# A change to a kernel

A Trainium2 kernel in raw Bass for eight cores. Each change is traced through the code before it is run; then its result is given, and at the end why.

## The inputs

From the reference program:

~~~python
kernel_name = 'mk_seq_postln_d1_jaxref_1024_cd1a77'
~~~

The reference program's inputs, by name, type and shape, before any split over the cores:

~~~text
L0_attn_x: float32 [16, 2048, 1024]
L0_attn_w_qkv: float32 [1024, 3072]
L0_attn_w_out: float32 [2048, 1024]
L0_attn_alpha: float32 [16]
L0_attn_beta: float32 [16]
L0_ffn_w_gate: int32 [3072, 1024]
L0_ffn_w_up: int32 [3072, 1024]
L0_ffn_w_down: int32 [1024, 3072]
~~~

## The kernel

This version passes the check below. Parts that the changes do not touch are left out, as marked.

~~~python
import numpy as np
import ml_dtypes
from contextlib import ExitStack
import concourse.bass as bass
import concourse.mybir as mybir
from concourse.bass_utils import run_bass_kernel_spmd
F32 = mybir.dt.float32
BF16 = mybir.dt.bfloat16
I32 = mybir.dt.int32
AF = mybir.ActivationFunctionType
OP = mybir.AluOpType
NCORE = 8
SEQ = 2
T = 2048
DM = 1024
NH = 16
ST = 512
NST = T // ST
NCH = ST // 128
NJ = DM // 128
NU = 3072 // 128
NCK = NU // 2
NPR = NJ // 2
NSG = SEQ * NST
NR = 6
W_STEPS = 2 * NJ
N_STEPS = NU
NSTEP = NSG * (W_STEPS + N_STEPS)
S127_2 = float(np.float32(1.0) / (np.float32(127.0) * np.float32(127.0)))
INV_EPS = 1.0e6
CV = {
# ... lines 32 to 38 left out
PE_PRO = ("k0 q0 v0 k1 q1 den0.0 den0.1 v1 k2 q2 den1.0 den1.1 v2 k3 q3 den2.0 "
          "den2.1 v3 den3.0 den3.1 wp0.5")
PE_CY = ("k0 w0 v0 w1 q0 n0.0 den0.0 n0.1 den0.1 k1 n1.0 n1.1 v1 q1 "
# ... lines 42 to 44 left out
ACT_PRO = ("cq0 cq1 cq2 ek0 cq3 eq0 cq4 ek1 cq5 rc0.0 rc0.1 eq1 cq6 cq7 ek2 "
           "cq8 rc1.0 rc1.1 eq2 cq9 cq10 ek3 cq11 rc2.0 rc2.1 eq3 cwp0 "
           "cwp1 rc3.0 rc3.1 cwp2 cwp3 cwp4 cwp5")
ACT_CY = ("ek0 cwo6 cwo7 sqa0 eq0 sqa1 rc0.0 rc0.1 ek1 sqb0 eq1 sqb1 "
# ... lines 49 to 51 left out
DVE_PRO = ("kphi0 sk0.0 sk0.1 kv0 qphi0 sv0.0 sv0.1 stc0 kphi1 sk1.0 sk1.1 "
# ... lines 53 to 55 left out
DVE_CY = ("kphi0 sk0.0 sk0.1 z0.0 z0.1 z0.2 z0.3 kv0 sv0.0 sv0.1 z1.0 z1.1 "
          "nma0 z1.2 z1.3 nma1 qphi0 dr0.0 y0 dr0.1 stc0 nu0.0 nu0.1 y1 "
          "of0.0 r0.0 r0.1 r0.2 r0.3 of0.1 kphi1 sk1.0 sk1.1 r1.0 r1.1 nmb0 "
          "r1.2 r1.3 nmb1 kv1 sv1.0 sv1.1 qphi1 "
          "dr1.0 h0 dr1.1 h1 stc1 nu1.0 nu1.1 h2 of1.0 o0 o1 o2 o3 h3 of1.1 "
          "h4 kphi2 sk2.0 h5 sk2.1 kv2 sv2.0 h6 sv2.1 h7 qphi2 h8 dr2.0 "
          "dr2.1 h9 stc2 nu2.0 nu2.1 h10 of2.0 kphi3 h11 of2.1 sk3.0 h12 "
          "sk3.1 kv3 sv3.0 h13 sv3.1 h14 qphi3 h15 dr3.0 dr3.1 h16 stc3 "
          "nu3.0 nu3.1 h17 of3.0 h18 of3.1 h19 h20 h21 h22 h23")
FROM_NEXT = ("k", "v", "q", "den", "ek", "eq", "rc", "kphi", "sk", "kv", "sv",
             "qphi", "dr", "stc", "nu", "of", "cq", "cwp", "wp")
FROM_LAST = ("n", "r", "nmb", "sqb", "o")
def steps(pro, cyc):
    for cy in range(-1, NSG + 1):
        for tok in (pro if cy < 0 else cyc).split():
            kind = tok.rstrip("0123456789.")
            nums = tok[len(kind):].split(".")
            sg = cy
            if kind in FROM_NEXT:
                sg = cy + 1
            elif kind in FROM_LAST:
                sg = cy - 1
            if 0 <= sg < NSG:
                yield kind, sg, int(nums[0]), int(nums[-1])
def w_step(sg, h2, j):
    return (0 if sg == 0 else W_STEPS + 40 * (sg - 1)) + h2 * NJ + j
def n_step(sg, h2, m):
    return W_STEPS + 40 * sg + (W_STEPS if sg + 1 < NSG else 0) + h2 * NCK + m
def ring_source(n):
    if n < W_STEPS:
        return "w", 0, n // NJ, n % NJ
    sg, r = divmod(n - W_STEPS, 40)
    if sg + 1 < NSG:
        if r < W_STEPS:
            return "w", sg + 1, r // NJ, r % NJ
        r -= W_STEPS
    return "n", sg, r // NCK, r % NCK
def is_cast(n):
    return n < W_STEPS or 2 * W_STEPS <= n < 2 * W_STEPS + N_STEPS
def ring_loads(n):
    return sum(not is_cast(k) for k in range(n % NR, n + 1, NR))
def build_nc():
    nc = bass.Bass("TRN2", target_bir_lowering=False,
                   dynamic_dma_scratch_size=8192)
    x_in = nc.dram_tensor("x", [SEQ, T, DM], F32, kind="ExternalInput").ap()
    wq_in = nc.dram_tensor("wq", [12, 128, 2048], F32,
                           kind="ExternalInput").ap()
    wo_in = nc.dram_tensor("wo", [W_STEPS, 128, 1024], F32,
                           kind="ExternalInput").ap()
    wg_in = nc.dram_tensor("wg", [NCK, 128, 2048], I32,
                           kind="ExternalInput").ap()
    wu_in = nc.dram_tensor("wu", [NCK, 128, 2048], I32,
                           kind="ExternalInput").ap()
    wd_in = nc.dram_tensor("wd", [N_STEPS, 128, 1024], I32,
                           kind="ExternalInput").ap()
    ab_in = nc.dram_tensor("ab", [1, 2 * NH], F32, kind="ExternalInput").ap()
    cv_in = nc.dram_tensor("cv", [128, 8], F32, kind="ExternalInput").ap()
    bones_in = nc.dram_tensor("bones", [128, 128], BF16,
                              kind="ExternalInput").ap()
    ones1_in = nc.dram_tensor("ones1", [1, 128], F32, kind="ExternalInput").ap()
    out_d = nc.dram_tensor("out", [SEQ, T, DM], F32, kind="ExternalOutput").ap()
    wq_s = nc.dram_tensor("wq_s", [12, 128, 2048], BF16, kind="Internal").ap()
    wg_s = nc.dram_tensor("wg_s", [NCK, 128, 2048], BF16, kind="Internal").ap()
    wu_s = nc.dram_tensor("wu_s", [NCK, 128, 2048], BF16, kind="Internal").ap()
    wo_s = nc.dram_tensor("wo_s", [W_STEPS, 128, 1024], BF16,
                          kind="Internal").ap()
    wd_s = nc.dram_tensor("wd_s", [N_STEPS, 128, 1024], BF16,
                          kind="Internal").ap()
    xbf_d = nc.dram_tensor("xbf", [SEQ, T, DM], BF16, kind="Internal").ap()
    ctx = ExitStack()
    e = ctx.enter_context
    def sb(name, cols, dt, parts=128):
        return e(nc.sbuf_tensor(name, [parts, cols], dt))
# ... lines 129 to 136 left out
    wq_buf = sb("wq_buf", 3 * 2048, BF16)
    wg_buf = sb("wg_buf", 3 * 2048, BF16)
    wu_buf = sb("wu_buf", 3 * 2048, BF16)
    ring = sb("ring", NR * 1024, BF16)
    xbm = sb("xbm", NCH * DM, BF16)
    xT = sb("xT", NJ * ST, BF16)
    work = sb("work", NCH * DM, F32)
    ebuf = sb("ebuf", 1024, F32)
    kphi = sb("kphi", 1024, F32)
    kvb = sb("kvb", 1024, F32)
    qb = [sb(f"qb{i}", 1024, F32) for i in range(2)]
    runs = sb("runs", 8 * ST, F32)
    denr = [sb(f"denr{i}", 1024, BF16) for i in range(2)]
    denc = [sb(f"denc{i}", 1024, F32) for i in range(2)]
    concat = sb("concat", 2 * NJ * ST, BF16)
    y1T = sb("y1T", NJ * ST, BF16)
    y1b = [sb(f"y1b{i}", NCH * DM, BF16) for i in range(2)]
    sgb = [sb(f"sgb{i}", ST, BF16) for i in range(4)]
    hbuf = sb("hbuf", NU * ST, BF16)
    junk = sb("junk", DM, BF16)
    pst = sb("pst", 4 * 1024, I32)
    stat = sb("stat", 48, F32)
    for name, (idx, val) in CV.items():
        nc.const_aps.register(F32, val, cv_sb[:, idx:idx + 1])
    A_ps = e(nc.psum_tensor("A_ps", [128, 1024], F32))
    B_ps = e(nc.psum_tensor("B_ps", [128, 1024], F32))
    C_ps = e(nc.psum_tensor("C_ps", [128, 1024], F32))
    D_ps = e(nc.psum_tensor("D_ps", [128, 1024], F32))
    def bank(c):
        return (C_ps, D_ps)[c // 2][:, (c % 2) * 512:(c % 2) * 512 + 512]
    def sem(name):
        return e(nc.semaphore(name))
    s_const = sem("s_const")
    s_x0 = [sem(f"s_x0{i}") for i in range(NCH)]
    s_ast = [sem(f"s_ast{i}") for i in range(3)]
    s_pst = [sem(f"s_pst{i}") for i in range(4)]
    s_xbf = [sem(f"s_xbf{i}") for i in range(NSG)]
    s_xbm = sem("s_xbm")
    s_xt = sem("s_xt")
    s_yt = sem("s_yt")
    s_wq = [sem(f"s_wq{i}") for i in range(3)]
    s_wg = [sem(f"s_wg{i}") for i in range(3)]
    s_wu = [sem(f"s_wu{i}") for i in range(3)]
    s_ring = [sem(f"s_ring{i}") for i in range(NR)]
    s_out = sem("s_out")
    st_wq = [sem(f"st_wq{i}") for i in range(12)]
    st_wo = [sem(f"st_wo{i}") for i in range(8)]
    st_wg = [sem(f"st_wg{i}") for i in range(12)]
    st_wu = [sem(f"st_wu{i}") for i in range(12)]
    st_wd = [sem(f"st_wd{i}") for i in range(12)]
    p_bc = sem("p_bc")
    p_k = sem("p_k")
    p_v = sem("p_v")
    p_q = sem("p_q")
    p_den = sem("p_den")
    p_ring = sem("p_ring")
    p_g = sem("p_g")
    p_u = sem("p_u")
    g_cast = sem("g_cast")
    g_dr = sem("g_dr")
    g_nu = sem("g_nu")
# ... lines 198 to 222 left out
    v_nmb = sem("v_nmb")
    v_y1 = sem("v_y1")
    v_h = sem("v_h")
    v_r2 = sem("v_r2")
    v_o = sem("v_o")
    def cvap(name, parts=128):
        return cv_sb[0:parts, CV[name][0]:CV[name][0] + 1]
    def ast(i):
        return hbuf[:, i % 3 * 4096:i % 3 * 4096 + 4096].bitcast(F32)
    def x_t(sg):
        return xT if sg else y1T
    def two(ap):
        return ap.rearrange("p (o t) -> p o t", o=2)
    def q_twice(a, jj):
        return qb[a % 2][:, jj * 512:(jj + 1) * 512].rearrange(
            "p (o t) -> p o t", o=1).broadcast_to([128, 2, 512])
    def ks_runs(jj):
        return runs[:, jj * 2048 + 1024:jj * 2048 + 2048]
    def kv_runs(jj):
        return runs[:, jj * 2048:jj * 2048 + 1024]
    block = e(nc.Block())
    @block.sync
    def _(s):
        for dst, src in ((cv_sb, cv_in), (bones_sb, bones_in),
                         (ones1_sb, ones1_in), (ab_sb, ab_in)):
            s.dma_start(out=dst[:], in_=src).then_inc(s_const, 16)
        def stage_a(i):
            if i >= 3:
                s.wait_ge(a_cast, i - 2)
            for half in range(2):
                src = (wq_in[i][:, half * 1024:half * 1024 + 1024] if i < 12
                       else wo_in[2 * (i - 12) + half])
                s.dma_start(out=ast(i)[:, half * 1024:half * 1024 + 1024],
                            in_=src).then_inc(s_ast[i % 3], 16)
        def stage_p(n):
            if n >= 4:
                s.wait_ge(g_cast, n - 3)
            if n < 48:
                src = (wg_in, wu_in)[n // 2 % 2][n // 4][
                    :, n % 2 * 1024:n % 2 * 1024 + 1024]
            else:
                src = wd_in[n - 48]
            s.dma_start(out=pst[:, n % 4 * 1024:n % 4 * 1024 + 1024],
                        in_=src).then_inc(s_pst[n % 4], 16)
        def fill_a(i):
            s.wait_ge(a_cast, i + 1)
            if i < 12:
                t = i % 3
                s.dma_start(out=wq_s[i],
                            in_=wq_buf[:, t * 2048:(t + 1) * 2048]).then_inc(
                                st_wq[i], 16)
            else:
                n = 2 * (i - 12)
                s.dma_start(
                    out=wo_s[n:n + 2].rearrange("s p f -> p s f"),
                    in_=ring[:, n % NR * 1024:(n % NR + 2) * 1024].rearrange(
                        "p (s f) -> p s f", s=2)).then_inc(st_wo[n // 2], 16)
            if i + 3 < 20:
                stage_a(i + 3)
        def fill_gu(m):
            slot = m % 3
            for half, (buf, scratch, st) in enumerate((
                    (wg_buf, wg_s, st_wg), (wu_buf, wu_s, st_wu))):
                for a in range(2):
                    n = 4 * m + 2 * half + a
                    s.wait_ge(g_cast, n + 1)
                    stage_p(n + 4)
                s.dma_start(out=scratch[m],
                            in_=buf[:, slot * 2048:(slot + 1) * 2048]
                            ).then_inc(st[m], 16)
        def fill_d(i):
            n = n_step(0, 0, 0) + i
            s.wait_ge(g_cast, 48 + i + 1)
            if i + 4 < N_STEPS:
                stage_p(48 + i + 4)
            s.dma_start(out=wd_s[i],
                        in_=ring[:, n % NR * 1024:(n % NR + 1) * 1024]
                        ).then_inc(st_wd[i // 2], 16)
        def x_transpose(sg):
            sq, st = divmod(sg, NST)
            if sg:
                s.wait_ge(s_xbf[sg], 64)
            if sg > 1:
                s.wait_ge(p_q, 4 * sg)
            for c in range(NCH):
                r0 = st * ST + c * 128
                if sg == 0:
                    s.wait_ge(v_x0, c + 1)
                s.dma_start(
                    out=x_t(sg).ap().rearrange("p (j t) -> p j t", j=NJ)[
                        :, :, c * 128:(c + 1) * 128],
                    in_=(xbf_d[sq, r0:r0 + 128, :] if sg else
                         xbm[:, c * DM:(c + 1) * DM]).rearrange(
                        "p (j f) -> p j f", j=NJ),
                    transpose=True).then_inc(s_xt, 16)
        def y1_transpose(sg):
            for c in range(NCH):
                s.wait_ge(v_y1, sg * 4 + c + 1)
                if sg:
                    s.wait_ge(p_u, NU * sg)
                else:
                    s.wait_ge(p_q, NPR)
                s.dma_start(
                    out=y1T.ap().rearrange("p (j t) -> p j t", j=NJ)[
                        :, :, c * 128:(c + 1) * 128],
                    in_=y1b[sg % 2][:, c * DM:(c + 1) * DM].rearrange(
                        "p (j f) -> p j f", j=NJ),
                    transpose=True).then_inc(s_yt, 16)
        def load_xbm(sg):
            sq, st = divmod(sg, NST)
            s.wait_ge(s_xbf[sg], 64)
            s.wait_ge(v_z, 8 * sg)
            for c in range(NCH):
                r0 = st * ST + c * 128
                s.dma_start(out=xbm[:, c * DM:(c + 1) * DM],
                            in_=xbf_d[sq, r0:r0 + 128, :]).then_inc(s_xbm, 16)
        def after_wo(sg):
            y1_transpose(sg)
            if sg + 1 < NSG:
                load_xbm(sg + 1)
        def load_wq(idx, t):
            i = 3 * (idx % NPR) + t
            s.wait_ge(st_wq[i], 16)
            s.wait_ge((p_k, p_q, p_v)[t], idx)
            s.dma_start(out=wq_buf[:, t * 2048:(t + 1) * 2048],
                        in_=wq_s[i]).then_inc(s_wq[t], 16)
        def load_gu(M):
            if M < NCK:
                fill_gu(M)
                return
            m, slot = M % NCK, M % 3
            s.wait_ge(st_wg[m], 16)
            s.wait_ge(p_g, 2 * (M - 2))
            s.dma_start(out=wg_buf[:, slot * 2048:(slot + 1) * 2048],
                        in_=wg_s[m]).then_inc(s_wg[slot], 16)
            s.wait_ge(st_wu[m], 16)
            s.wait_ge(p_u, 2 * (M - 2))
            s.dma_start(out=wu_buf[:, slot * 2048:(slot + 1) * 2048],
                        in_=wu_s[m]).then_inc(s_wu[slot], 16)
        def load_ring(n):
            kind, sg, h2, i = ring_source(n)
            if sg == 0:
                if kind == "n":
                    fill_d(h2 * NCK + i)
                elif i % 2 == 1:
                    fill_a(12 + n // 2)
                return
            if kind == "w":
                i += h2 * NJ
                s.wait_ge(st_wo[i // 2], 16)
            else:
                i += h2 * NCK
                s.wait_ge(st_wd[i // 2], 32)
            s.wait_ge(p_ring, n - NR + 1)
            s.dma_start(out=ring[:, (n % NR) * 1024:(n % NR + 1) * 1024],
                        in_=(wo_s if kind == "w" else wd_s)[i]).then_inc(
                            s_ring[n % NR], 16)
        for c in range(NCH):
            s.dma_start(out=work[:, c * DM:(c + 1) * DM],
                        in_=x_in[0, c * 128:c * 128 + 128, :]).then_inc(
                            s_x0[c], 16)
        stage_a(0)
        x_transpose(0)
        stage_a(1)
        stage_a(2)
        for i in range(9):
            fill_a(i)
        x_transpose(1)
        for i in range(9, 13):
            fill_a(i)
        load_wq(NPR, 0)
        fill_a(13)
        load_wq(NPR, 1)
        load_wq(NPR, 2)
        for n in range(4):
            stage_p(n)
        for i in range(14, 18):
            fill_a(i)
        fill_gu(0)
        fill_gu(1)
        for kind, sg, a, b in steps("", PE_CY):
            if kind in ("k", "v", "q"):
                idx = sg * NPR + a
                if idx + 1 < NPR * NSG:
                    load_wq(idx + 1, "kqv".index(kind))
                if sg == 1 and kind == "q" and a == 0:
                    fill_gu(2)
                    after_wo(0)
                if kind == "q" and a == NPR - 1 and sg + 1 < NSG:
                    x_transpose(sg + 1)
            elif kind == "w":
                for j in range(6 if sg == 0 and a == 0 else 0, NJ):
                    if w_step(sg, a, j) + NR < NSTEP:
                        load_ring(w_step(sg, a, j) + NR)
            elif kind == "n":
                for m in range(6 * b, 6 * b + 6):
                    if n_step(sg, a, m) + NR < NSTEP:
                        load_ring(n_step(sg, a, m) + NR)
                if a == 0 and b == 0 and sg + 1 < NSG:
                    after_wo(sg + 1)
            elif kind == "g" and a % 2 == 1:
                M = sg * NCK + a // 2 + 3
                if M < NSG * NCK:
                    load_gu(M)
    @block.gpsimd
    def _(g):
        def cast_x(sg):
            sq, st = divmod(sg, NST)
            for c in range(NCH):
                r0 = st * ST + c * 128
                g.dma_start(out=xbf_d[sq, r0:r0 + 128, :],
                            in_=x_in[sq, r0:r0 + 128, :]).then_inc(
                                s_xbf[sg], 16)
        def cast(n, dst):
            g.wait_ge(s_pst[n % 4], 16 * (n // 4 + 1))
            g.tensor_copy(dst, pst[:, n % 4 * 1024:n % 4 * 1024 + 1024]
                          ).then_inc(g_cast, 1)
        def cast_gu(m):
            for half, (buf, used, st) in enumerate(((wg_buf, p_g, st_wg),
                                                    (wu_buf, p_u, st_wu))):
                if m >= 3:
                    g.wait_ge(used, 2 * (m - 2))
                    g.wait_ge(st[m - 3], 16)
                for a in range(2):
                    o = m % 3 * 2048 + a * 1024
                    cast(4 * m + 2 * half + a, buf[:, o:o + 1024])
        for pr in range(NPR):
            if pr == 1:
                cast_x(1)
            g.wait_ge(v_q, pr + 1)
            g.wait_ge(v_scan, 8 * pr + 4)
            for b in range(2):
                if pr:
                    g.wait_ge(p_den, 2 * pr - 1 + b)
                g.tensor_tensor(two(denr[b].ap()), q_twice(pr, b),
                                two(ks_runs(b)), OP.mult).then_inc(g_dr, 1)
            if pr + 1 < NPR:
                g.wait_ge(v_scan, 8 * (pr + 1))
                g.wait_ge(v_st, pr + 1)
                for b in range(2):
                    g.tensor_tensor(two(kv_runs(b)), q_twice(pr, b),
                                    two(kv_runs(b)), OP.mult).then_inc(g_nu, 1)
        for m in range(NCK):
            cast_gu(m)
            if m == 5:
                cast_x(2)
        for i in range(N_STEPS):
            n = n_step(0, 0, 0) + i
            g.wait_ge(p_ring, n - NR + 1)
            if i >= NR:
                g.wait_ge(st_wd[(i - NR) // 2], 32)
            cast(48 + i, ring[:, n % NR * 1024:(n % NR + 1) * 1024])
        cast_x(3)
        for sg in range(NSG):
            sq, st = divmod(sg, NST)
            for c in range(NCH):
                r0 = st * ST + c * 128
                g.wait_ge(v_o, 4 * sg + c + 1)
                g.dma_start(out=out_d[sq, r0:r0 + 128, :],
                            in_=work[:, c * DM:(c + 1) * DM]).then_inc(
                                s_out, 16)
            if sg + 4 < NSG:
                cast_x(sg + 4)
        g.wait_ge(s_out, 64 * NSG)
    @block.tensor
    def _(t):
        t.wait_ge(v_dec, 1)
        t.wait_ge(s_const, 64)
        t.matmul(A_ps[:, 0:2 * NH], ones1_sb[:], dtmp_sb[:], start=True,
                 stop=True).then_inc(p_bc, 1)
        def qkv_group(sg, slot, ps):
            for sub in range(2):
                woff = slot * 2048 + sub * 1024
                for ki in range(NJ):
                    m = t.matmul(
                        ps[:, sub * 512:sub * 512 + 512],
                        wq_buf[:, woff + ki * 128:woff + (ki + 1) * 128],
                        x_t(sg)[:, ki * ST:(ki + 1) * ST],
                        start=(ki == 0), stop=(ki == NJ - 1))
            return m
        def wq_ready(idx, slot):
            if idx < NPR:
                t.wait_ge(a_cast, 3 * idx + slot + 1)
            else:
                t.wait_ge(s_wq[slot], 16 * (idx - 3))
        def ring_ready(n):
            if n < W_STEPS:
                t.wait_ge(a_cast, 12 + n // 2 + 1)
            elif is_cast(n):
                t.wait_ge(g_cast, 48 + n - 2 * W_STEPS + 1)
            else:
                t.wait_ge(s_ring[n % NR], 16 * ring_loads(n))
        def unit(wbuf, U, ps):
            woff = (U // 2 % 3) * 2048 + U % 2 * 1024
            for ki in range(NJ):
                m = t.matmul(
                    ps[:, U % 2 * 512:U % 2 * 512 + 512],
                    wbuf[:, woff + ki * 128:woff + (ki + 1) * 128],
                    y1T[:, ki * ST:(ki + 1) * ST],
                    start=(ki == 0), stop=(ki == NJ - 1))
            return m
        n_kv = n_den = 0
        for kind, sg, a, b in steps(PE_PRO, PE_CY):
            idx = sg * NPR + a
            if kind == "k":
                if a == 0:
                    t.wait_ge(s_xt, 64 * (sg + 1))
                if idx == 0:
                    t.wait_ge(v_dc, 1)
                else:
                    t.wait_ge(a_q, idx)
                wq_ready(idx, 0)
# ... lines 535 to 547 left out
            elif kind == "den":
                if sg == 0:
                    t.wait_ge(g_dr, 2 * idx + b + 1)
                else:
                    t.wait_ge(v_dr, 2 * (idx - NPR) + b + 1)
                t.wait_ge(v_kv, n_kv)
# ... lines 554 to 562 left out
            elif kind in ("w", "wp"):
                h2, js = a, range(NJ)
                if kind == "wp":
                    h2, js = 0, range(a, b + 1)
                elif sg == 0 and a == 0:
                    js = range(6, NJ)
                for j in js:
                    n = w_step(sg, h2, j)
                    ring_ready(n)
                    if h2 == 0:
                        t.wait_ge(v_of, 8 * sg + j + 1)
                    for dec in range(2):
                        kt = dec * NJ + j
                        for c in range(NCH):
                            if j == 0 and dec == 0:
                                if h2 == 1:
                                    t.wait_ge(v_z, 8 * sg + c + 1)
                                elif sg and c == 0:
                                    t.wait_ge(a_sil, NU * sg)
                                elif sg and c == 2:
                                    t.wait_ge(v_h, NU * sg)
                            m = t.matmul(
                                bank(c),
                                concat[:, kt * ST + c * 128:
                                       kt * ST + (c + 1) * 128],
                                ring[:, (n % NR) * 1024 + dec * 512:
                                     (n % NR) * 1024 + dec * 512 + 512],
                                start=(j == 0 and dec == 0),
                                stop=(j == NJ - 1 and dec == 1))
                    m.then_inc(p_ring, 1)
            elif kind == "n":
                for k in range(6 * b, 6 * b + 6):
                    n = n_step(sg, a, k)
                    ring_ready(n)
                    for half in range(2):
                        kt = 2 * k + half
                        for c in range(NCH):
                            if kt == 0:
                                if a == 1:
                                    t.wait_ge(v_r2, 8 * sg + c + 1)
                                elif sg + 1 < NSG:
                                    t.wait_ge(v_z, 8 * (sg + 1) + 4 + c + 1)
                                elif c == 0:
                                    t.wait_ge(v_h, NU * NSG)
                            m = t.matmul(
                                bank(c),
                                hbuf[:, kt * ST + c * 128:
                                     kt * ST + (c + 1) * 128],
                                ring[:, (n % NR) * 1024 + half * 512:
                                     (n % NR) * 1024 + half * 512 + 512],
                                start=(kt == 0), stop=(kt == NU - 1))
                    m.then_inc(p_ring, 1)
            elif kind == "g":
                U = sg * NU + a
                M = U // 2
                if a == 0:
                    t.wait_ge(s_yt, 64 * (sg + 1))
                if a >= 2:
                    t.wait_ge(a_sil, U - 1)
                elif sg:
                    t.wait_ge(v_r2, 8 * (sg - 1) + 4 + a + 1)
                else:
                    t.wait_ge(v_z, 4 + a + 1)
                if M < NCK:
                    t.wait_ge(g_cast, 4 * M + 2)
                else:
                    t.wait_ge(s_wg[M % 3], 16 * (M // 3 - 3))
                unit(wg_buf, U, C_ps).then_inc(p_g, 1)
                if a >= 2:
                    t.wait_ge(v_h, U - 1)
                elif sg:
                    t.wait_ge(v_r2, 8 * (sg - 1) + 4 + 2 + a + 1)
                else:
                    t.wait_ge(v_z, 4 + 2 + a + 1)
                if M < NCK:
                    t.wait_ge(g_cast, 4 * M + 4)
                else:
                    t.wait_ge(s_wu[M % 3], 16 * (M // 3 - 3))
                unit(wu_buf, U, D_ps).then_inc(p_u, 1)
    @block.scalar
    def _(s):
        s.wait_ge(s_const, 64)
        s.activation(dtmp_sb[:], ab_sb[:], AF.Sigmoid).then_inc(a_dec, 1)
        s.wait_ge(a_dec, 1)
        s.activation(dtmp_sb[:], dtmp_sb[:], AF.Relu,
                     bias=cvap("neg_eps8", 1)).then_inc(a_dec, 1)
        def cast(i, dst):
            s.wait_ge(s_ast[i % 3], 32 * (i // 3 + 1))
            s.activation(dst, ast(i), AF.Copy).then_inc(a_cast, 1)
        n_sq = n_lnv = 0
        for kind, sg, a, b in steps(ACT_PRO, ACT_CY):
            idx = sg * NPR + a
            n = 2 * idx + b
            if kind == "cq":
                pr, t = divmod(a, 3)
                if pr:
                    s.wait_ge((p_k, p_q, p_v)[t], pr)
                    s.wait_ge(st_wq[a - 3], 16)
                cast(a, wq_buf[:, t * 2048:(t + 1) * 2048])
            elif kind == "cwp" or (kind == "cwo" and sg == 0):
                n0 = 2 * a
                if n0 >= NR:
                    s.wait_ge(p_ring, n0 + 2 - NR)
                    s.wait_ge(st_wo[a - 3], 16)
                cast(12 + a, ring[:, n0 % NR * 1024:(n0 % NR + 2) * 1024])
            elif kind == "ek":
                s.wait_ge(p_k, idx + 1)
# ... lines 670 to 693 left out
            elif kind in ("sqa", "sqb"):
                so = 0 if kind == "sqa" else 24
                if kind == "sqa":
                    s.wait_ge(v_nma, 2 * sg + a + 1)
                else:
                    s.wait_ge(v_nmb, 2 * sg + a + 1)
                for c in (2 * a, 2 * a + 1):
                    if n_sq:
                        s.wait_ge(a_sq, n_sq)
                    s.activation(
                        junk[:], work[:, c * DM:(c + 1) * DM],
                        AF.Square, bias=stat[:, so + 8 + c:so + 9 + c],
                        accum_out=stat[:, so + 12 + c:so + 13 + c]
# ... lines 707 to 715 left out
                s.activation(rs, rs, AF.Exp, scale=cvap("neghalf")).then_inc(
                    a_rsta if kind == "sqa" else a_rstb, 1)
            elif kind == "s":
                U = sg * NU + a
                s.wait_ge(p_g, U + 1)
                if U >= 4:
                    s.wait_ge(v_h, U - 3)
# ... lines 723 to 726 left out
    def _(v):
# ... lines 728 to 731 left out
        v.tensor_copy(dbc_sb[:], A_ps[:, 0:2 * NH]).then_inc(v_dc, 1)
        for c in range(NCH):
            v.wait_ge(s_x0[c], 16)
            v.tensor_copy(xbm[:, c * DM:(c + 1) * DM],
                          work[:, c * DM:(c + 1) * DM]).then_inc(v_x0, 1)
        v.wait_ge(v_dc, 1)
        for dec in range(2):
# ... lines 739 to 744 left out
        v.wait_ge(v_dc, 5)
        def scans(sg, a, jj, src, dst, kd):
            j = 2 * a + jj
            for dec in range(2):
                sidx = j * 4 + kd * 2 + dec
                v.tensor_tensor_scan(
                    dst[:, dec * 512:(dec + 1) * 512],
                    dcols_sb[:, dec * 8 + j:dec * 8 + j + 1]
                    .broadcast_to([128, 512]),
                    src[:, jj * 512:(jj + 1) * 512],
                    0.0 if sg % NST == 0 else states_sb[:, sidx:sidx + 1],
                    OP.mult, OP.add).then_inc(v_scan, 1)
        n_add = 0
        for kind, sg, a, b in steps(DVE_PRO, DVE_CY):
            idx = sg * NPR + a
            n = 2 * idx + b
            if kind == "kphi":
                v.wait_ge(a_k, idx + 1)
                v.scalar_tensor_tensor(kphi[:], ebuf[:], 1.0, kphi[:],
                                       OP.min, OP.add).then_inc(v_kphi, 1)
            elif kind == "sk":
                v.wait_ge(v_kphi, idx + 1)
# ... lines 767 to 783 left out
            elif kind == "qphi":
                v.wait_ge(a_q, idx + 1)
                q = qb[a % 2]
                v.scalar_tensor_tensor(q[:], ebuf[:], 1.0, q[:], OP.min,
                                       OP.add).then_inc(v_q, 1)
            elif kind == "dr":
# ... lines 790 to 806 left out
            elif kind == "of":
                if idx < NPR - 1:
                    v.wait_ge(g_nu, n + 1)
                else:
                    v.wait_ge(v_nu, n - 5)
                v.wait_ge(a_rc, n + 1)
# ... lines 813 to 817 left out
            elif kind == "z":
                if b == 0:
                    v.wait_ge(p_ring, w_step(sg, a, NJ - 1) + 1)
                    if sg == 0:
                        v.wait_ge(v_x0, NCH)
                    else:
                        v.wait_ge(s_xbm, 64 * sg)
                    if sg > 1:
                        v.wait_ge(s_out, 64 * (sg - 1))
                o = b * DM + a * 512
                v.scalar_tensor_tensor(
# ... lines 829 to 853 left out
            elif kind == "h":
                U = sg * NU + a
                v.wait_ge(a_sil, U + 1)
                v.wait_ge(p_u, U + 1)
                v.tensor_tensor(hbuf[:, a * ST:(a + 1) * ST],
                                D_ps[:, U % 2 * 512:U % 2 * 512 + 512],
                                sgb[U % 4][:], OP.mult).then_inc(v_h, 1)
            elif kind == "r":
                v.wait_ge(p_ring, n_step(sg, a, NCK - 1) + 1)
                v.wait_ge(v_y1, 4 * min(sg + 2, NSG))
                if sg + 1 == NSG:
                    v.wait_ge(s_out, 64 * sg)
                o = b * DM + a * 512
                v.scalar_tensor_tensor(
# ... lines 868 to 882 left out
            elif kind == "o":
                v.wait_ge(a_rstb, 2 * sg + a // 2 + 1)
                z = work[:, a * DM:(a + 1) * DM]
                v.tensor_scalar(z, z, stat[:, 32 + a:33 + a],
                                stat[:, 40 + a:41 + a],
                                OP.add, OP.mult).then_inc(v_o, 1)
    ctx.close()
    return nc
def _prep_weights(w_qkv, w_out, w_gate, w_up, w_down):
    def tile_kmaj(w, t):
        return (w[:, t * 128:(t + 1) * 128].reshape(NJ, 128, 128)
                .transpose(1, 0, 2).reshape(128, NJ * 128))
# ... lines 895 to 901 left out
    for h2 in range(2):
# ... lines 903 to 910 left out
    wg = np.empty((NCK, 128, 2048), dtype=np.int32)
    wu = np.empty((NCK, 128, 2048), dtype=np.int32)
# ... lines 913 to 917 left out
    for h2 in range(2):
# ... lines 919 to 927 left out
    wq, wo, wg, wu, wd = _prep_weights(
        np.asarray(L0_attn_w_qkv, dtype=np.float32),
        np.asarray(L0_attn_w_out, dtype=np.float32),
        np.asarray(L0_ffn_w_gate, dtype=np.int32),
        np.asarray(L0_ffn_w_up, dtype=np.int32),
        np.asarray(L0_ffn_w_down, dtype=np.int32))
# ... lines 934 to 951 left out
def kernel(L0_attn_x, L0_attn_w_qkv, L0_attn_w_out, L0_attn_alpha,
           L0_attn_beta, L0_ffn_w_gate, L0_ffn_w_up, L0_ffn_w_down):
    in_maps = make_inputs(L0_attn_x, L0_attn_w_qkv, L0_attn_w_out,
                          L0_attn_alpha, L0_attn_beta, L0_ffn_w_gate,
                          L0_ffn_w_up, L0_ffn_w_down)
    nc = build_nc()
    res = run_bass_kernel_spmd(nc, in_maps, core_ids=list(range(NCORE)))
    out = np.concatenate(
        [np.asarray(r["out"], dtype=np.float32) for r in res.results], axis=0)
    return out.reshape(16, T, DM)
~~~

## The check

Each version is built for the chip and then run in the instruction-level simulator with its race detector on. The run must end, and the outputs must be finite and agree with the reference within bounds. A version can fail by a data race, a semaphore race, a deadlock, NaN or inf, wrong values, a read of memory that it has not written, or a refusal by the build. The simulator fills memory that was never written with NaN and refuses most reads of bytes that still belong to an earlier tile. The race detector takes semaphore waits and drains, with what follows from them, as order. Queue order serves between TensorE's matmuls and transposes, except in the row-tile case below; on another engine it does not order a compute instruction's write after an earlier compute instruction's read, whatever the distance. It also counts as data races, when nothing orders them, two engines on one PSUM bank and 32-partition quadrant, reads included; two matmuls from different row tiles of one tiling mode into one bank and quadrant; and two Pool instructions in which different Q7 cores both read or both write the same 16 partitions, the cores being counted from each operand's start partition. A wait on an engine's compute instruction covers its earlier compute instructions. Most reads of SBUF or PSUM bytes last written under another tensor's name are refused, padding included.

## Change 1, to the kernel above

~~~diff
--- before.py
+++ after.py
@@ -90,10 +90,40 @@
             return "w", sg + 1, r // NJ, r % NJ
         r -= W_STEPS
     return "n", sg, r // NCK, r % NCK
+def u_last(m):
+    return 1 + m % 3
+def d_last(i):
+    return 1 + i // 2 % 3
+def u_cast(M):
+    return M // NCK <= u_last(M % NCK)
 def is_cast(n):
-    return n < W_STEPS or 2 * W_STEPS <= n < 2 * W_STEPS + N_STEPS
+    kind, sg, h2, i = ring_source(n)
+    return sg == 0 if kind == "w" else sg <= d_last(h2 * NCK + i)
+def is_stored(n):
+    kind, sg, h2, i = ring_source(n)
+    return sg == (0 if kind == "w" else d_last(h2 * NCK + i))
 def ring_loads(n):
     return sum(not is_cast(k) for k in range(n % NR, n + 1, NR))
+def u_loads(M):
+    return sum(not u_cast(k) for k in range(M % 3, M + 1, 3))
+def gu_tiles(M):
+    if M < NCK:
+        yield "g", M, 0
+        yield "g", M, 1
+    if u_cast(M):
+        yield "u", M, 0
+        yield "u", M, 1
+def pool_tiles():
+    for M in range(3):
+        yield from gu_tiles(M)
+    for sg in range(NSG):
+        for M in range(NCK * sg + 3, min(NCK * sg + 15, NCK * NSG)):
+            yield from gu_tiles(M)
+        for i in range(N_STEPS):
+            if sg <= d_last(i):
+                yield "d", sg, i
+TILES = list(pool_tiles())
+TILE_NO = {t: n for n, t in enumerate(TILES)}
 def build_nc():
     nc = bass.Bass("TRN2", target_bir_lowering=False,
                    dynamic_dma_scratch_size=8192)
@@ -229,6 +259,12 @@
         return cv_sb[0:parts, CV[name][0]:CV[name][0] + 1]
     def ast(i):
         return hbuf[:, i % 3 * 4096:i % 3 * 4096 + 4096].bitcast(F32)
+    def ring_stored(eng, n):
+        kind, sg, h2, i = ring_source(n)
+        if is_stored(n) and kind == "w":
+            eng.wait_ge(st_wo[(h2 * NJ + i) // 2], 16)
+        elif is_stored(n):
+            eng.wait_ge(st_wd[(h2 * NCK + i) // 2], 16 + 16 * (i % 2))
     def x_t(sg):
         return xT if sg else y1T
     def two(ap):
@@ -255,13 +291,16 @@
                 s.dma_start(out=ast(i)[:, half * 1024:half * 1024 + 1024],
                             in_=src).then_inc(s_ast[i % 3], 16)
         def stage_p(n):
+            if n >= len(TILES):
+                return
             if n >= 4:
                 s.wait_ge(g_cast, n - 3)
-            if n < 48:
-                src = (wg_in, wu_in)[n // 2 % 2][n // 4][
-                    :, n % 2 * 1024:n % 2 * 1024 + 1024]
+            kind, M, a = TILES[n]
+            if kind == "d":
+                src = wd_in[a]
             else:
-                src = wd_in[n - 48]
+                src = (wg_in if kind == "g" else wu_in)[M % NCK][
+                    :, a * 1024:a * 1024 + 1024]
             s.dma_start(out=pst[:, n % 4 * 1024:n % 4 * 1024 + 1024],
                         in_=src).then_inc(s_pst[n % 4], 16)
         def fill_a(i):
@@ -279,25 +318,9 @@
                         "p (s f) -> p s f", s=2)).then_inc(st_wo[n // 2], 16)
             if i + 3 < 20:
                 stage_a(i + 3)
-        def fill_gu(m):
-            slot = m % 3
-            for half, (buf, scratch, st) in enumerate((
-                    (wg_buf, wg_s, st_wg), (wu_buf, wu_s, st_wu))):
-                for a in range(2):
-                    n = 4 * m + 2 * half + a
-                    s.wait_ge(g_cast, n + 1)
-                    stage_p(n + 4)
-                s.dma_start(out=scratch[m],
-                            in_=buf[:, slot * 2048:(slot + 1) * 2048]
-                            ).then_inc(st[m], 16)
-        def fill_d(i):
-            n = n_step(0, 0, 0) + i
-            s.wait_ge(g_cast, 48 + i + 1)
-            if i + 4 < N_STEPS:
-                stage_p(48 + i + 4)
-            s.dma_start(out=wd_s[i],
-                        in_=ring[:, n % NR * 1024:(n % NR + 1) * 1024]
-                        ).then_inc(st_wd[i // 2], 16)
+        def fill_p(n):
+            s.wait_ge(g_cast, n + 1)
+            stage_p(n + 4)
         def x_transpose(sg):
             sq, st = divmod(sg, NST)
             if sg:
@@ -347,36 +370,54 @@
             s.dma_start(out=wq_buf[:, t * 2048:(t + 1) * 2048],
                         in_=wq_s[i]).then_inc(s_wq[t], 16)
         def load_gu(M):
-            if M < NCK:
-                fill_gu(M)
-                return
-            m, slot = M % NCK, M % 3
-            s.wait_ge(st_wg[m], 16)
-            s.wait_ge(p_g, 2 * (M - 2))
-            s.dma_start(out=wg_buf[:, slot * 2048:(slot + 1) * 2048],
-                        in_=wg_s[m]).then_inc(s_wg[slot], 16)
-            s.wait_ge(st_wu[m], 16)
-            s.wait_ge(p_u, 2 * (M - 2))
-            s.dma_start(out=wu_buf[:, slot * 2048:(slot + 1) * 2048],
-                        in_=wu_s[m]).then_inc(s_wu[slot], 16)
+            sg, m = divmod(M, NCK)
+            slot = M % 3
+            wg = wg_buf[:, slot * 2048:(slot + 1) * 2048]
+            wu = wu_buf[:, slot * 2048:(slot + 1) * 2048]
+            if sg == 0:
+                for a in range(2):
+                    fill_p(TILE_NO["g", M, a])
+                s.dma_start(out=wg_s[m], in_=wg).then_inc(st_wg[m], 16)
+            else:
+                s.wait_ge(st_wg[m], 16)
+                if M - 3 < NCK:
+                    s.wait_ge(st_wg[M - 3], 16)
+                s.wait_ge(p_g, 2 * (M - 2))
+                s.dma_start(out=wg, in_=wg_s[m]).then_inc(s_wg[slot], 16)
+            if u_cast(M):
+                for a in range(2):
+                    fill_p(TILE_NO["u", M, a])
+                if sg == u_last(m):
+                    s.dma_start(out=wu_s[m], in_=wu).then_inc(st_wu[m], 16)
+            else:
+                s.wait_ge(st_wu[m], 16)
+                if (M - 3) // NCK == u_last((M - 3) % NCK):
+                    s.wait_ge(st_wu[(M - 3) % NCK], 16)
+                s.wait_ge(p_u, 2 * (M - 2))
+                s.dma_start(out=wu, in_=wu_s[m]).then_inc(s_wu[slot], 16)
         def load_ring(n):
             kind, sg, h2, i = ring_source(n)
-            if sg == 0:
-                if kind == "n":
-                    fill_d(h2 * NCK + i)
-                elif i % 2 == 1:
-                    fill_a(12 + n // 2)
-                return
+            here = ring[:, n % NR * 1024:(n % NR + 1) * 1024]
             if kind == "w":
                 i += h2 * NJ
+                if sg == 0:
+                    if i % 2 == 1:
+                        fill_a(12 + n // 2)
+                    return
                 s.wait_ge(st_wo[i // 2], 16)
             else:
                 i += h2 * NCK
+                if sg <= d_last(i):
+                    fill_p(TILE_NO["d", sg, i])
+                    if sg == d_last(i):
+                        s.dma_start(out=wd_s[i], in_=here).then_inc(
+                            st_wd[i // 2], 16)
+                    return
                 s.wait_ge(st_wd[i // 2], 32)
             s.wait_ge(p_ring, n - NR + 1)
-            s.dma_start(out=ring[:, (n % NR) * 1024:(n % NR + 1) * 1024],
-                        in_=(wo_s if kind == "w" else wd_s)[i]).then_inc(
-                            s_ring[n % NR], 16)
+            ring_stored(s, n - NR)
+            s.dma_start(out=here, in_=(wo_s if kind == "w" else wd_s)[i]
+                        ).then_inc(s_ring[n % NR], 16)
         for c in range(NCH):
             s.dma_start(out=work[:, c * DM:(c + 1) * DM],
                         in_=x_in[0, c * 128:c * 128 + 128, :]).then_inc(
@@ -398,15 +439,15 @@
             stage_p(n)
         for i in range(14, 18):
             fill_a(i)
-        fill_gu(0)
-        fill_gu(1)
+        load_gu(0)
+        load_gu(1)
         for kind, sg, a, b in steps("", PE_CY):
             if kind in ("k", "v", "q"):
                 idx = sg * NPR + a
                 if idx + 1 < NPR * NSG:
                     load_wq(idx + 1, "kqv".index(kind))
                 if sg == 1 and kind == "q" and a == 0:
-                    fill_gu(2)
+                    load_gu(2)
                     after_wo(0)
                 if kind == "q" and a == NPR - 1 and sg + 1 < NSG:
                     x_transpose(sg + 1)
@@ -437,15 +478,31 @@
             g.wait_ge(s_pst[n % 4], 16 * (n // 4 + 1))
             g.tensor_copy(dst, pst[:, n % 4 * 1024:n % 4 * 1024 + 1024]
                           ).then_inc(g_cast, 1)
-        def cast_gu(m):
-            for half, (buf, used, st) in enumerate(((wg_buf, p_g, st_wg),
-                                                    (wu_buf, p_u, st_wu))):
-                if m >= 3:
-                    g.wait_ge(used, 2 * (m - 2))
-                    g.wait_ge(st[m - 3], 16)
-                for a in range(2):
-                    o = m % 3 * 2048 + a * 1024
-                    cast(4 * m + 2 * half + a, buf[:, o:o + 1024])
+        def cast_gu(M):
+            for kind, _, a in gu_tiles(M):
+                used, st, buf, last = ((p_g, st_wg, wg_buf, 0) if kind == "g"
+                                       else (p_u, st_wu, wu_buf,
+                                             u_last((M - 3) % NCK)))
+                if M >= 3:
+                    g.wait_ge(used, 2 * (M - 2))
+                    if (M - 3) // NCK == last:
+                        g.wait_ge(st[(M - 3) % NCK], 16)
+                o = M % 3 * 2048 + a * 1024
+                cast(TILE_NO[kind, M, a], buf[:, o:o + 1024])
+        def cast_d(sg, i):
+            n = n_step(sg, 0, 0) + i
+            g.wait_ge(p_ring, n - NR + 1)
+            ring_stored(g, n - NR)
+            cast(TILE_NO["d", sg, i],
+                 ring[:, n % NR * 1024:(n % NR + 1) * 1024])
+        def store_out(sg):
+            sq, st = divmod(sg, NST)
+            for c in range(NCH):
+                r0 = st * ST + c * 128
+                g.wait_ge(v_o, 4 * sg + c + 1)
+                g.dma_start(out=out_d[sq, r0:r0 + 128, :],
+                            in_=work[:, c * DM:(c + 1) * DM]).then_inc(
+                                s_out, 16)
         for pr in range(NPR):
             if pr == 1:
                 cast_x(1)
@@ -462,27 +519,21 @@
                 for b in range(2):
                     g.tensor_tensor(two(kv_runs(b)), q_twice(pr, b),
                                     two(kv_runs(b)), OP.mult).then_inc(g_nu, 1)
-        for m in range(NCK):
-            cast_gu(m)
-            if m == 5:
-                cast_x(2)
-        for i in range(N_STEPS):
-            n = n_step(0, 0, 0) + i
-            g.wait_ge(p_ring, n - NR + 1)
-            if i >= NR:
-                g.wait_ge(st_wd[(i - NR) // 2], 32)
-            cast(48 + i, ring[:, n % NR * 1024:(n % NR + 1) * 1024])
-        cast_x(3)
+        for M in range(3):
+            cast_gu(M)
         for sg in range(NSG):
-            sq, st = divmod(sg, NST)
-            for c in range(NCH):
-                r0 = st * ST + c * 128
-                g.wait_ge(v_o, 4 * sg + c + 1)
-                g.dma_start(out=out_d[sq, r0:r0 + 128, :],
-                            in_=work[:, c * DM:(c + 1) * DM]).then_inc(
-                                s_out, 16)
-            if sg + 4 < NSG:
-                cast_x(sg + 4)
+            for M in range(NCK * sg + 3, min(NCK * sg + 15, NCK * NSG)):
+                cast_gu(M)
+                if sg == 0 and M == 5:
+                    cast_x(2)
+                if sg and M == NCK * sg + 4:
+                    store_out(sg - 1)
+                    if sg + 2 < NSG:
+                        cast_x(sg + 2)
+            for i in range(N_STEPS):
+                if sg <= d_last(i):
+                    cast_d(sg, i)
+        store_out(NSG - 1)
         g.wait_ge(s_out, 64 * NSG)
     @block.tensor
     def _(t):
@@ -509,7 +560,8 @@
             if n < W_STEPS:
                 t.wait_ge(a_cast, 12 + n // 2 + 1)
             elif is_cast(n):
-                t.wait_ge(g_cast, 48 + n - 2 * W_STEPS + 1)
+                _, sg, h2, i = ring_source(n)
+                t.wait_ge(g_cast, TILE_NO["d", sg, h2 * NCK + i] + 1)
             else:
                 t.wait_ge(s_ring[n % NR], 16 * ring_loads(n))
         def unit(wbuf, U, ps):
@@ -624,7 +676,7 @@
                 else:
                     t.wait_ge(v_z, 4 + a + 1)
                 if M < NCK:
-                    t.wait_ge(g_cast, 4 * M + 2)
+                    t.wait_ge(g_cast, TILE_NO["g", M, 1] + 1)
                 else:
                     t.wait_ge(s_wg[M % 3], 16 * (M // 3 - 3))
                 unit(wg_buf, U, C_ps).then_inc(p_g, 1)
@@ -634,10 +686,10 @@
                     t.wait_ge(v_r2, 8 * (sg - 1) + 4 + 2 + a + 1)
                 else:
                     t.wait_ge(v_z, 4 + 2 + a + 1)
-                if M < NCK:
-                    t.wait_ge(g_cast, 4 * M + 4)
+                if u_cast(M):
+                    t.wait_ge(g_cast, TILE_NO["u", M, 1] + 1)
                 else:
-                    t.wait_ge(s_wu[M % 3], 16 * (M // 3 - 3))
+                    t.wait_ge(s_wu[M % 3], 16 * u_loads(M))
                 unit(wu_buf, U, D_ps).then_inc(p_u, 1)
     @block.scalar
     def _(s):
~~~

### Trace

1. The hunks in the diff's order:
- The helpers `u_last`, `d_last`, `u_cast`, `is_stored`, `u_loads`, `gu_tiles` and the `TILES` list set which wu and wd tiles Pool casts again, and in which group each is stored.
- `ring_stored` waits on `st_wo` or `st_wd`.
- `stage_p` reads `TILES` and fills the `pst` slots under `s_pst`.
- `fill_gu` and `fill_d` become `fill_p`, `load_gu` and `load_ring`. These touch `wg_buf`, `wu_buf`, `ring`, the scratch tensors, `st_wg`, `st_wu`, `st_wd`, `s_wu` and `s_ring`.
- On Pool, `cast_gu`, `cast_d` and `store_out` are reordered per group.
- The TensorE waits on `g_cast` and `s_wu` are renumbered.

2. Tile order. Pool casts M 0..2, then per group M = 12sg+3 .. 12sg+14, then d(sg). SP calls `load_gu(0)`, `load_gu(1)`, then `load_gu(2)` at q0 of cycle 0. After that, odd g tokens give M = 12sg + a//2 + 3, which is 12sg+3 for a=1 and 12sg+14 for a=23. The d fills come from w and n tokens of the following cycle. Could a g token of that cycle come before them? Part of `PE_CY` is left out, but g a=0 waits `v_r2` at `8 * (sg - 1) + 4 + a + 1`, which needs the n1 products, so g follows n. The orders agree.

3. Staging. `stage_p(n)` waits `g_cast >= n - 3`, so cast n-4 has left slot n%4. The first four tiles are staged directly, and `fill_p(n)` stages n+4 after `g_cast >= n+1`. The end is cut by `if n >= len(TILES)`. Pool waits `16 * (n // 4 + 1)` on one semaphore per slot, with one DMA in flight on it. This place is in order.

4. wu slots. M and M-3 share m%3, hence the same `u_last`, so a slot is cast up to a fixed group and loaded after it.
- M=3: Pool waits `p_u >= 2`; M-3=0 is in group 0, `u_last(0)`=1, so there is no store to wait for.
- M=15 (group 1, m=3, `u_last`=1): M-3=12 is in group 1 and is stored, so `st_wu[0] >= 16` is waited.
- M=24 (group 2, m=0): loaded. It waits `st_wu[0]`, then `st_wu[9]` for M-3=21, and `p_u >= 44`. `u_loads(24)`=1, so TensorE waits 16.
- Each `st_wu[m]` gets one store only. No conflict arises on wu.

5. wg slots. M=12 is loaded after `st_wg[0]`, `st_wg[9]` (since M-3=9 < 12) and `p_g >= 20`. TensorE waits 16*(12//3-3)=16. Its g casts wait `st_wg[M-3]` for M 3..11. All reads and writes there have a wait.

6. Does Pool's new order hang? Take cycle c. `store_out(c-1)` stands after `cast_gu(12c+4)`, whose cast, if any, needs `p_u >= 24c+4`, units a=0..3. TensorE a=3 needs h0 and h1 only, and `DVE_CY` has o0..o3 between h2 and h3, so v_o arrives. z of c+1 waits `s_out >= 64c`, covered by that store. `cast_x(sg+2)` gives groups 2..7 for sg 0..5; `x_transpose(c+2)` at q3 of cycle c waits on it, and `qphi3` stands between h11 and h12, well after o. In group 7 M runs 87..95, so `store_out(6)` is met at 88 and `store_out(7)` at the end. The printed lines show no cycle.

7. Ring, d casts. For group 1, n_step(1,0,0)=16+40+16=72. d(1,0) has n=72 and waits `p_ring >= 67`; n-6=66 is w(2) step 10, loaded and not stored, so `ring_stored` adds nothing. d(1,6) has n=78; n-6=72 is d(1,0), `d_last(0)`=1, so it is stored. The wait is `16 + 16 * (i % 2)` on `st_wd[0]`, that is 16. The removed line waited `st_wd[(i - NR) // 2], 32`.

8. Who increments `st_wd[0]`? `st_wd[i // 2]` receives 16 from the store of i=0 and 16 from the store of i=1; both have `d_last`=1 and both are stored in group 1. Is the store of d(1,1) held back until Pool's wait for 16 has passed? On SP it follows only `fill_p(TILE_NO["d", 1, 1])`, which waits `g_cast` for cast 1 and stages a tile under an already met wait. Pool makes casts 0..5 before it reaches the wait ahead of cast 6. The second store is free to be issued, and to increment, before that wait. SP does not wait for the first store between the two either.

9. Does DMA order save it? The Trainium skill's DMA page says completion is not FIFO per issuing engine, that each of up to 16 engines posts its own increment, and that two DMAs in flight on one semaphore can meet a wait before the first has landed. So, where the first store can still be reading its slot of `ring` at the wait, 16 on such a semaphore may be made up by either store, or by parts of both. The cast that waited then writes that slot. `p_ring` orders only the TensorE reads, not the store's read.

10. The other even waits have the same form: d(1,7) waits 32, which is the full sum and sound; d(1,12) after d(1,6) waits 16 on `st_wd[3]`. On SP, w(3) loads wait on d(1,18) (`st_wd[9] >= 16`) with the store of d(1,19) already issued. Reads of `wd_s` wait 32, the full sum.

11. Ring from the w side: load w(1) step 0, n=16, n-6=10 is w(0), so `st_wo[5] >= 16`, with one DMA per semaphore. w(2) steps 0..5 follow d(0,18..23), which are not stored. TensorE waits `TILE_NO["d", sg, ...] + 1` or `ring_loads(n)`, which counts loads per slot. Both count right.

12. Weighing. New operands are ordinary copies and DMAs of existing shapes. Staging, wu, wg, Pool order and ring counts hold. The fault is the wait for 16 on a semaphore that two unordered stores raise, first met by d(1,6) in cycle 2. It does not depend on a rare schedule, since the second increment is unordered with the wait by structure. The slot overwrite is its consequence, so a data-race report is the second possibility. The forecast is a semaphore race.

Verdict before the run: it fails with a semaphore race (chance of passing: 12 in 100).

### Result

The version failed with a semaphore race.

~~~text
SemaphoreRace: Pool (I-2803) waits for semaphore $184 st_wd1 >= 16, which can be met by SP (I-1071) (incremented it to 16) and also by SP (I-1075) (incremented it to 32): on hardware the wait may pass after either.
~~~

## Trying a fix

Steps 8 to 10 found this fault. $184 is `st_wd1`, shared by tiles 2 and 3 (`d_last` 2). Pool's I-2803 is `ring_stored` before cast d(2,8); SP's I-1071 and I-1075 store d(2,2) and d(2,3). The try gives every even-tile wait the full 32.

~~~diff
--- before.py
+++ after.py
@@ -265,5 +265,5 @@
             eng.wait_ge(st_wo[(h2 * NJ + i) // 2], 16)
         elif is_stored(n):
-            eng.wait_ge(st_wd[(h2 * NCK + i) // 2], 16 + 16 * (i % 2))
+            eng.wait_ge(st_wd[(h2 * NCK + i) // 2], 32)
     def x_t(sg):
         return xT if sg else y1T
~~~

Each `st_wd` semaphore gets exactly two stores, both in one group, so 32 is its total and covers the needed one. The new risk is a deadlock. SP issues both stores of a pair back to back, six and five steps before the slot's next writer, and they need only casts Pool has already made. The removed code waited 32 at the same distance. The remaining risk is a second fault in the reordered Pool casts or stores, hidden by this report. Chance of passing: 82 in 100.

The patched version passed the check.

The pass confirms that waiting for 32 clears the report and brings no deadlock in the simulator; the patched version was not run on a chip. The patch cures the fault, since 32 is the sum of both stores in a pair. The write that reuses an even tile's ring slot now also waits for the odd tile's store. The try's "back to back" is loose: between the two stores of a pair, `fill_p` makes SP wait on `g_cast` and, while tiles remain, issue a staging load. That wait is for a cast Pool makes before it reaches the changed wait, so the argument against a deadlock stands. The casts and scratch stores of the change stay.

## Why change 1 failed

The rule that decides the case is in the Trainium skill's DMA page: with two DMAs in flight on one semaphore, increments of the second can fill the count awaited from the first, so a partial count does not by itself show that a given store is done, unless the other's increments are ordered after that store's or after the wait; the full sum does show it. Before the change Pool waited `st_wd[(i - NR) // 2], 32`, which was that sum. A chip is exposed too (not run): the cast of d(2,8) may overwrite ring bytes that the store of d(2,2) still reads, leaving wrong data in `wd_s`.

The trace in hindsight. The forecast before the run was right. Steps 7 to 9 decided it.

Step 12's "first met by d(1,6) in cycle 2" is not what the message reports: it names `st_wd1`, whose only Pool wait for 16 precedes d(2,8). The d(1,6) wait on `st_wd[0]` has the same form in the code; why it was not the one reported, the message does not say.

Step 6 misplaces `qphi3`: in `DVE_CY` it stands between h14 and h15, not between h11 and h12. That is still after o0..o3, so the step's conclusion is unchanged. Step 2 leaned partly on left-out lines of `PE_CY`, but the `v_r2` wait it quotes is printed. The second place named in step 10, SP's wait for 16 on `st_wd[9]`, goes through `ring_stored` too and waits for 32 in the patched version. The pass of that version bears out, for the simulator, that steps 2 to 6 and 11 hid no further fault.

To carry over. When a change replaces a wait for the full sum of a shared DMA semaphore by a wait for part of it, look at every DMA that raises it and that the wait is not meant to count. Its increments are safe if they are ordered after the wait, or after the increments that the wait counts; if neither holds, the partial count names no particular DMA.
